# A change to a kernel

A Trainium2 kernel in raw Bass. Each change is traced through the code before it is run; then its result is given, and at the end why.

## The inputs

From the reference program:

~~~python
kernel_name = 'mk_conv_attn_hybrid_d2_conv_nchw512_r2_44bffa'
~~~

The reference program's inputs, by name, type and shape:

~~~text
x: float32 [4, 256, 32, 32]
L0_conv_wq: float32 [32, 256]
L0_conv_wk: float32 [32, 256]
L0_conv_wv: float32 [256, 256]
L0_conv_gamma: float32 [1]
L1_attn_gn_scale: float32 [256]
L1_attn_gn_bias: float32 [256]
L1_attn_w_qkv: float32 [256, 768]
L1_attn_b_qkv: float32 [768]
L1_attn_w_proj: float32 [256, 256]
L1_attn_b_proj: float32 [256]
L1_ffn_Wr: float32 [256, 8]
L1_ffn_br: float32 [8]
L1_ffn_W1: float32 [8, 256, 1024]
L1_ffn_b1: float32 [8, 1024]
L1_ffn_W2: float32 [8, 1024, 256]
L1_ffn_b2: float32 [8, 256]
~~~

## The kernel

This version passes the check below. Parts that the changes do not touch are left out, as marked.

~~~python
from contextlib import ExitStack
import numpy as np
import concourse.bass as bass
from concourse import mybir
F32 = mybir.dt.float32
F32R = mybir.dt.float32r
I32 = mybir.dt.int32
ALU = mybir.AluOpType
ACT = mybir.ActivationFunctionType
AX = mybir.AxisListType
P = 128
B, C, N = 4, 256, 1024
CT = C // P
NB = N // P
HALF = 512
D = 32
# ... lines 17 to 19 left out
E, H = 8, 1024
KC = H // P
TB = B * NB
TILES = TB + E - 1
# ... lines 24 to 35 left out
    def __init__(self, eng, sem, base=0):
        self.eng, self.sem, self.base, self.n = eng, sem, base, 0
# ... lines 38 to 42 left out
def raw(ap):
    return ap.bitcast(F32)
def flat(bank_pair):
    return bank_pair.rearrange("p a n -> p (a n)")
# ... lines 47 to 58 left out
class Phase:
    def __init__(self, nc, ctx, tag):
        self.nc, self.ctx, self.tag = nc, ctx, tag
    def sb(self, name, shape, dt=F32):
        return self.ctx.enter_context(self.nc.sbuf_tensor(self.tag + name, shape, dt))
    def ps(self, name, shape):
        return self.ctx.enter_context(self.nc.psum_tensor(self.tag + name, shape, F32))
# ... lines 66 to 70 left out
def layer_norm(nc, st, done, lnt, res, mv, var, rstd, tmp, blocks=range(NB)):
    some = slice(blocks[0], blocks[-1] + 1)
# ... lines 73 to 76 left out
        last = nc.vector.tensor_scalar(lnt[:, j, :], res[:, j, :], mv[:, j, 0:1], rstd[:, j:j + 1],
                                       ALU.subtract, ALU.mult)
    last.then_inc(done, 1)
def moments(nc, st, mv, bst, pause, blocks=range(NB), done=None):
    st.wait()
    nc.vector.memset(pause[:, :], 0.0)
    for j in blocks:
        aggregate = nc.vector.bn_aggr(mv[:, j, :], bst[:, j, :])
        if done is not None and j == NB - 1:
            aggregate.then_inc(done, 1)
# ... lines 87 to 90 left out
        last = nc.tensor.transpose(dst[:, j // 4, j % 4 * P:(j % 4 + 1) * P], blocks(j), ident[:, :])
# ... lines 92 to 103 left out
class Heads:
# ... lines 105 to 110 left out
        self.mrow = [self.sb(f"mrow_{x}", [NB, P], F32R) for x in ("hi", "lo")]
# ... lines 112 to 116 left out
    def sb(self, name, shape, dt=F32):
        return self.memory.enter_context(self.nc.sbuf_tensor("s_" + name, shape, dt, side="right"))
# ... lines 119 to 124 left out
    def load(self, sp, io, t, j):
# ... lines 126 to 128 left out
        for st, parts in zip(self.stk[s], ((q_hi, q_lo, q_hi), (k_hi, k_hi, k_lo))):
            for r, part in enumerate(parts):
                sp.dma_start(raw(st[r * D:(r + 1) * D, :]), part).then_inc(self.stack_in[s], 16)
        sp.dma_start(self.vh[s][:, :, :],
                     io["v_scr"][:, bass.ds(h, 1)].rearrange("p o (j d) -> p (o j) d", d=D)).then_inc(self.stack_in[s], 16)
    def maxima(self, pe, ps_m, g, s, nb, first=False):
        n_st, m_st = self.stk[s]
        for half in range(2):
# ... lines 137 to 141 left out
        for half in range(2):
# ... lines 143 to 145 left out
    def least(self, dve, t, j, first=False):
# ... lines 147 to 151 left out
    def max_turn(self, pe, dst, ident, t, j):
        pe.wait_ge(self.v_mh, SLOTS * t + j + 1)
        self.nc.tensor.transpose(dst[0:NB, 0:P], self.nmaxes[:, :], ident[:, :]).then_inc(self.pe_maxt, 1)
    def row_hi(self, act, src, t, j, first=False):
# ... lines 156 to 159 left out
    def row_lo(self, dve, src, t, j):
        dve.wait_ge(self.a_mrow, SLOTS * t + j + 1)
        self.nc.vector.tensor_tensor(self.mrow[1][:, :], src[0:NB, 0:P], raw(self.mrow[0][:, :]), ALU.subtract).then_inc(self.v_mrow, 1)
    def max_rows(self, sp, t, j):
        sp.wait_ge(self.v_mrow, SLOTS * t + j + 1)
        for part in range(2):
            sp.dma_start(raw(self.stk[j % SLOTS][0][STACK + part:STACK + part + 1, :]),
                         raw(self.mrow[part][:, :])).then_inc(self.maxrow_in[j % SLOTS], 16)
def conv_phase(nc, io, keep, hd):
    with ExitStack() as ctx:
        ph = Phase(nc, ctx, "a_")
        sb, ps, sem = ph.sb, ph.ps, ph.sems
        ident, gmat = keep["ident"], sb("gmat", [P, P])
        w_qk0, w_v0 = sb("w_qk0", [P, CT, 2 * D]), sb("w_v0", [P, CT, C])
        w_qk1, w_v1 = sb("w_qk1", [P, CT, 4, P]), sb("w_v1", [P, CT, C])
        w_qk1s = [sb(f"w_qk1_{x}", [P, CT, 4, P], F32R) for x in ("hi", "lo")]
        w_v1s = [sb(f"w_v1_{x}", [P, CT, C], F32R) for x in ("hi", "lo")]
        b_qk1, gnw = sb("b_qk1", [P, 4]), sb("gnw", [P, CT, 2])
        b_v1, b_pr, gamma = sb("b_v1", [P, C]), sb("b_pr", [P, C]), sb("gamma", [P, 1])
        x_c, x_t = sb("x_c", [P, CT, N]), [sb(f"x_t{k}", [P, NB, C]) for k in range(2)]
        res, lnt = [sb(f"res{k}", [P, NB, C]) for k in range(2)], sb("lnt", [P, NB, C])
# ... lines 181 to 185 left out
        expd = sb("expd", [P, NB, N])
        hi0, lo0 = sb("conv_hi", [2 * D, N], F32R), sb("conv_lo", [2 * D, N], F32R)
        hi = [sb(f"head_hi{s}", [P, N], F32R) for s in range(2)]
        lo = [sb(f"head_lo{s}", [P, N], F32R) for s in range(2)]
# ... lines 190 to 198 left out
        ps_e = [ps(f"ps_e{k}", [P, 2, HALF]) for k in range(2)]
# ... lines 200 to 205 left out
        spilled, v_stored = [sem(f"spilled{s}") for s in range(2)], hd.v_stored
# ... lines 207 to 212 left out
        v_lo, v_v1, v_sums, g_res = sem("v_lo", "v_v1", "v_sums", "g_res")
# ... lines 214 to 217 left out
        w2_hi = sb("w2_hi", [P, PIECE], F32R)
        w2_in, w2_lo_out = [sem(f"w2_in{k}") for k in range(2)], [sem(f"w2_lo_out{k}") for k in range(2)]
        w2_hi_out, g_whi, g_wlo = sem("w2_hi_out", "g_whi", "g_wlo")
# ... lines 221 to 227 stand in the diff
            (w_v1[:, :, :], io["w_v1"].rearrange("(t p) m -> p t m", p=P)),
            (b_qk1[:, :], io["b_qk1"]), (gnw[:, :, :], io["gnw"]),
            (b_v1[:, :], io["b_v1"].partition_broadcast(P)),
# ... lines 231 to 234 left out
        with nc.Block(no_gpsimd_drain=True) as block:
            @block.sync
            def _(sp):
                def image_in(b):
                    sp.dma_start(x_c[:, :, :], io["x_c"][b].rearrange("(t p) n -> p t n", p=P)).then_inc(xc_in, 16)
                def stacks(b):
# ... lines 241 to 245 left out
                    for st, parts in ((n_st, (k_hi, k_lo, k_hi)), (m_st, (q_hi, q_hi, q_lo))):
                        for r, part in enumerate(parts):
                            sp.dma_start(raw(st[r * D:(r + 1) * D, :]), raw(part)).then_inc(stack_in, 16)
                def max_rows(b):
                    sp.wait_ge(a_mrow, b + 1)
                    for part in range(2):
                        sp.dma_start(raw(stk[b % 2][0][STACK + part:STACK + part + 1, :]),
                                     raw(mrow[part * NB:(part + 1) * NB, :])).then_inc(maxrow_in, 16)
# ... lines 254 to 257 left out
                def heads_out(b):
                    for it in range(4):
                        g, k = it // 2, it % 2
# ... lines 261 to 269 stand in the diff
                    sp.dma_start(io["v_scr"][:, b * NH:(b + 1) * NH].rearrange("p h x -> p (h x)"),
                                 vhead[:, :, :, :].rearrange("p h j d -> p (h j d)")).then_inc(v_stored, 16)
                sp.dma_start(w_qk0[:, :, :], io["w_qk0"].rearrange("(t p) m -> p t m", p=P)).then_inc(qk0_in, 16)
                for half, arrived in enumerate((xc_half_in, xc_in)):
# ... lines 274 to 283 left out
                for b in range(B):
                    if b == 2:
                        for s in range(2):
                            sp.wait_ge(spilled[s], 64)
# ... lines 288 to 300 left out
                for s in range(2):
                    sp.wait_ge(spilled[s], 64 * B)
            @block.gpsimd
            def _(pool):
# ... lines 305 to 312 left out
                def w2_split(n):
# ... lines 314 to 320 left out
                    nc.gpsimd.tensor_tensor(w2_raw[:, k, :].bitcast(F32R), w2_raw[:, k, :], raw(w2_hi[:, :]), ALU.subtract).then_inc(g_wlo, 1)
                    pool.dma_start(io["w2_scr"][0, e][:, cols], raw(w2_hi[:, :])).then_inc(w2_hi_out, 16)
# ... lines 323 to 334 left out
                for b in range(B):
# ... lines 336 to 340 left out
                    for n, (normed, count, rows) in enumerate(parts):
                        pool.wait_ge(normed, count)
                        nc.gpsimd.tensor_tensor(r[:, rows, :], r[:, rows, :], lnt[:, rows, :], ALU.add).then_inc(g_res, 1)
# ... lines 344 to 346 left out
                    nc.gpsimd.tensor_tensor(r[:, :, :], r[:, :, :], over_blocks(b_pr[:, :], NB), ALU.add).then_inc(g_res, 1)
# ... lines 348 to 356 left out
            def _(act):
                def project(b):
# ... lines 359 to 361 left out
                    nc.scalar.activation(hi0[:, :], flat(ps_m[0:2 * D]), ACT.Copy).then_inc(a_hi0, 1)
# ... lines 363 to 373 left out
                def exponentials(b, after):
                    for m in range(NB):
# ... lines 376 to 378 left out
                        nc.scalar.activation(expd[:, m, :], flat(ps_e[m % 2]), ACT.Exp).then_inc(a_exp, 1)
                        if after and 1 <= m <= PIECES:
                            values_piece(b + 1, m - 1)
                def heads_in(b):
# ... lines 383 to 388 left out
                    for t in range(CT):
                        for h, done in ((h_hi, a_hhi), (h_c, a_h)):
                            nc.scalar.activation(h[:, t, :], flat(ps_e[t]), ACT.Identity,
# ... lines 392 to 400 stand in the diff
                    values_piece(0, n)
                act.wait_ge(consts_in, all_consts)
                nc.scalar.activation(w_qk1s[0][:, :, :, :].rearrange("p t g m -> p (t g m)"),
# ... lines 404 to 406 left out
                for b in range(-1, B):
                    if b >= 1:
                        heads_in(b - 1)
                    if b + 1 < B:
# ... lines 411 to 413 left out
                        exponentials(b + 1, after=(b + 2 < B))
                heads_in(B - 1)
            @block.tensor
            def _(pe):
# ... lines 418 to 454 left out
                def max_turn(b):
# ... lines 456 to 460 left out
                    nc.tensor.transpose(turned_max, raw(msplit[:, :]), ident[:, :]).then_inc(pe_maxt, 1)
# ... lines 462 to 487 left out
                def norms(b, part):
                    if part == 0:
                        pe.wait_ge(v_ln, b + 1)
                        for t in range(CT):
                            turn(nc, ps_e[t], lambda j: lnt[:, j, t * P:(t + 1) * P], ident).then_inc(pe_lnt, 1)
                    else:
                        if b + 2 < B:
                            pe.wait_ge(v_max, 2 * (NB * (b + 2) + part))
                        else:
                            pe.wait_ge(hd.v_max, 2 * (part if b < B - 1 else NB))
                        pe.wait_ge(*((v_gst, 2 * b + 2), (v_gdev, b + 1))[part - 1])
                        nc.tensor.matmul(sums, gmat[:, :], (mvc[:, :, 0], gw[:, :])[part - 1], start=True, stop=True).then_inc(pe_gn, 1)
                        pe.wait_ge(v_sums, 2 * b + part)
                def heads_qk(b, it):
                    pe.wait_ge(a_hhi, 2 * b + 2)
                    if it < CT:
                        pe.wait_ge(a_h, 2 * b + it + 1)
                    if b == 0 and it == 0:
                        pe.wait_ge(v_wlo, 2)
                    if it >= 2:
                        pe.wait_ge(v_lo, 4 * b + it - 1)
                    products = ((0, h_hi), (1, h_hi), (0, h_lo))
                    for i, (w, h) in enumerate(products):
                        if i == 2 and it == 0:
                            pe.wait_ge(v_hlo, 2 * b + 2)
                        for half in range(2):
                            for t in range(CT):
                                last = nc.tensor.matmul(ps_e[it % 2][:, half, :], w_qk1s[w][:, t, it, :],
# ... lines 516 to 518 left out
                def heads_v(b, q):
                    pe.wait_ge(v_lo, 4 * b + 3 + q)
                    for j in range(4):
                        toks = slice((4 * q + j) * P, (4 * q + j + 1) * P)
                        products = [(h[:, t, toks], w_v1s[w][:, t, :]) for h, w in ((h_hi, 0), (h_hi, 1), (h_lo, 0)) for t in range(CT)]
                        for i, (h, w) in enumerate(products):
                            last = nc.tensor.matmul(ps_e[q][:, j // 2, j % 2 * C:(j % 2 + 1) * C], h, w,
                                                    start=(i == 0), stop=(i == len(products) - 1))
                    last.then_inc(pe_v1, 1)
                def turn_half(half):
                    pe.wait_ge(*((v_lnh, 1), (v_ln, B))[half])
                    if half == 0:
# ... lines 531 to 537 stand in the diff
                        if g % NB == 0:
                            pe.wait_ge(*hd.loaded(hd.stack_in, 16 * STACK_DMAS, 0, g // NB))
                        if g == 0:
# ... lines 541 to 554 left out
                for b in range(-1, B):
                    for j in range(NB if b >= 0 else 0):
                        outputs(b, j)
                        if b:
                            for part, n in precedes.get(j, ()):
                                part(b - 1, n)
# ... lines 561 to 584 left out
                done = NB
# ... lines 586 to 598 left out
            def _(dve):
# ... lines 600 to 606 left out
                def project(b):
                    dve.wait_ge(a_hi0, b + 1)
                    nc.vector.tensor_tensor(lo0[:, :], flat(ps_m[0:2 * D]), raw(hi0[:, :]), ALU.subtract).then_inc(v_lo0, 1)
# ... lines 610 to 614 left out
                def split_max(b):
# ... lines 616 to 623 left out
                    nc.vector.tensor_tensor(msplit[:, NB:2 * NB], nmaxes[:, :], raw(msplit[:, 0:NB]), ALU.subtract).then_inc(v_split, 1)
                def residual(b, j):
# ... lines 626 to 634 left out
                    nc.vector.scalar_tensor_tensor(res[b % 2][:, j, :], ps_v[:, j % 2, 0:C], rg[:, :], x_t[b % 2][:, j, :],
                                                   ALU.mult, ALU.add).then_inc(v_res0, 1)
                    dve.wait_ge(v_res0, NB * b + j + 1)
                    st.did(nc.vector.bn_stats(bst[:, j, :], res[b % 2][:, j, :]))
                def norm_half(half):
                    b, blocks = B - 1, HALVES[half]
                    moments(nc, st, mv, bst, pause, blocks)
                    st.wait()
                    if half == 0:
                        dve.wait_ge(g_res, 2 * b - 1)
                    layer_norm(nc, st, (v_lnh, v_ln)[half], lnt, res[b % 2], mv, var, rstd, tmp, blocks)
# ... lines 646 to 651 left out
                def norms(b, part):
# ... lines 653 to 668 left out
                    elif part == 1:
# ... lines 670 to 672 left out
                        nc.vector.tensor_tensor(gdev[:, :], mvc[:, :, 0], mg[:, :], ALU.subtract).then_inc(v_gd1, 1)
# ... lines 674 to 676 left out
                        nc.vector.tensor_tensor(gw[:, :], gdev[:, :], mvc[:, :, 1], ALU.add).then_inc(v_gdev, 1)
                    else:
                        dve.wait_ge(pe_gn, 2 * b + 2)
                        nc.vector.tensor_scalar(var[:, 0:CT], sums, GN_EPS, None, ALU.add).then_inc(v_sums, 1)
# ... lines 681 to 686 left out
                        nc.vector.tensor_tensor(gab[:, 1, :], gnw[:, :, 1], tmp[:, 0:CT], ALU.subtract).then_inc(v_gab, 1)
                def split_weights():
                    for n, (w, s) in enumerate(((w_qk1, w_qk1s), (w_v1, w_v1s))):
                        flat_w = lambda x: x[:, :, :, :].rearrange("p t g m -> p (t g m)") if n == 0 else x[:, :, :].rearrange("p t m -> p (t m)")
                        dve.wait_ge(a_whi, n + 1)
                        nc.vector.tensor_tensor(flat_w(s[1]), flat_w(w), raw(flat_w(s[0])), ALU.subtract).then_inc(v_wlo, 1)
                def split_h(b):
                    for t in range(CT):
                        dve.wait_ge(a_hhi, 2 * b + t + 1)
                        dve.wait_ge(a_h, 2 * b + t + 1)
                        if b:
                            dve.wait_ge(pe_v1, 2 * b)
# ... lines 699 to 706 stand in the diff
                        dve.wait_ge(v_stored, 16 * b)
                    nc.vector.tensor_tensor(vhead[:, :, 4 * q:4 * q + 4, :].rearrange("p h j d -> p j h d"),
                                            flat(ps_e[q]).rearrange("p (j h d) -> p j h d", h=NH, d=D),
                                            b_v1[:, :].rearrange("p (o h d) -> p o h d", o=1, d=D).to_broadcast([P, 4, NH, D]),
                                            ALU.add).then_inc(v_v1, 1)
# ... lines 712 to 726 left out
                for b in range(B):
                    for j in range(NB):
                        if b:
                            for part, n in precedes.get(j, ()):
                                part(b - 1, n)
                        if b + 1 < B and not (b and j == NB - 1):
                            block_max(b + 1, j)
                            if j == NB - 1:
                                split_max(b + 1)
# ... lines 736 to 749 stand in the diff
                        project(b + 2)
                norm_half(1)
                hd.row_lo(dve, ps_v[:, 0, :], 0, 0)
                done = NB
                for n in range(3):
                    norms(B - 1, n)
                    more = TAIL_BLOCKS.get(("norms", n), 0)
                    head_blocks(done, more)
                    done += more
                split_h(B - 1)
                for n in range(4):
                    heads_qk(B - 1, n)
                    more = TAIL_BLOCKS.get(("qk", n), 0)
                    head_blocks(done, more)
                    done += more
                for n in range(2):
                    heads_v(B - 1, n)
def head_phase(nc, io, keep, sems, hd):
    with ExitStack() as ctx:
        ph = Phase(nc, ctx, "h_")
        sb, ps, sem = ph.sb, ph.ps, ph.sems
        HEADS = B * NH
        ident, ones = keep["ident"], sb("ones", [P, D])
        hd.slots(range(EARLY, SLOTS))
        stk, vh = hd.stk, hd.vh
        expd = sb("expd", [P, NB, N])
# ... lines 776 to 780 left out
        ps_m, ps_e = keep["ps_v0"], [keep["ps_v1"], ps("ps_e1", [P, 2, HALF])]
# ... lines 782 to 801 left out
        with nc.Block(no_gpsimd_drain=True) as block:
            @block.sync
            def _(sp):
                sp.dma_start(ones[:, :], io["allones"][:, 0:D]).then_inc(ones_in, 16)
                def head(t, j, first=False, left=SLOTS):
# ... lines 807 to 809 left out
                    if not first:
# ... lines 811 to 814 left out
                        if j == 2:
                            sp.dma_start(raw(keep["w2_hi"][:, bass.ds(t, 1)]).rearrange("p o k m -> p (o k m)"),
                                         io["w2_scr"][0, bass.ds(t, 1)].rearrange("o p m -> (o p) m")).then_inc(sems["w_in"], 16)
                            sp.dma_start(keep["w2_rest"][:, bass.ds(t, 1)].rearrange("p o k m -> p (o k m)"),
                                         io["w2"][bass.ds(t, 1)][:, :, SPLIT * C:KC * C].rearrange("o p m -> (o p) m")).then_inc(sems["w_in"], 16)
# ... lines 820 to 831 left out
            def _(pool):
                for s in range(EARLY, SLOTS):
                    nc.gpsimd.memset(raw(stk[s][1][STACK:ROWS, :]), 1.0).then_inc(g_set, 1)
                    pool.wait_ge(g_set, s - EARLY + 1)
                nc.gpsimd.memset(padding[:, 0:C], 0.0).then_inc(g_zero, 1)
                pool.dma_start(padding[:, C:C + 1].bitcast(I32), io["pad_id"]).then_inc(pad_in, 16)
# ... lines 838 to 840 left out
                def head(t, j, first=False, left=SLOTS):
# ... lines 842 to 844 left out
                    for m in range(1, ADDED):
# ... lines 846 to 851 left out
                        nc.gpsimd.tensor_tensor(total[:, :], (expd[:, 0, :] if m == 1 else total[:, :]), expd[:, m, :],
                                                ALU.add).then_inc(g_add, 1)
                stream(pool, head)
            @block.scalar
            def _(act):
# ... lines 857 to 861 left out
                def head(t, j, first=False, left=SLOTS):
                    h = SLOTS * t + j
                    for m in range(NB):
# ... lines 865 to 869 left out
                        nc.scalar.activation(expd[:, m, :], flat(ps_e[m % 2]), ACT.Exp, scale=SCALE).then_inc(a_exp, 1)
# ... lines 871 to 876 left out
                def values_in(i):
                    act.wait_ge(sems["pe_vt"], i + 1)
                    nc.scalar.activation(vals_c[:, i, :], flat(ps_m), ACT.Copy).then_inc(sems["a_vt"], 1)
# ... lines 880 to 882 left out
            def _(pe):
                nc.tensor.transpose(ps_o[1][:, 0:P], ident[:, :], ident[:, :]).then_inc(pe_ot, 1)
                nc.tensor.transpose(ps_o[1][:, 0:P], ident[:, :], ident[:, :]).then_inc(pe_sum, 1)
# ... lines 886 to 928 left out
                def head(t, j, first=False, left=SLOTS):
# ... lines 930 to 936 left out
                    def step_maxima(i):
                        ahead = 1 if i < 2 else 2
# ... lines 939 to 979 left out
            def _(dve):
# ... lines 981 to 992 left out
                def head(t, j, first=False, left=SLOTS):
                    h = SLOTS * t + j
                    for i in range(NB):
                        ahead = 1 if i < 2 else 2
# ... lines 997 to 1009 left out
READY_IMAGES = 2
READY = READY_IMAGES * NB - (E - 1)
SCANNED = 1
class Schedule:
    def __init__(self, nc, ctx):
        def sb(name, shape, dt=F32):
            return ctx.enter_context(nc.sbuf_tensor("tab_" + name, shape, dt))
        self.nc = nc
        self.v_step, self.v_experts, self.v_start = (ctx.enter_context(nc.semaphore(n)) for n in
# ... lines 1019 to 1023 left out
        self.over = self.tiled[:, 0:TB, :].rearrange("p t e -> p (t e)").rearrange("p (e t) -> p e t", t=TB)
# ... lines 1025 to 1035 left out
        over = self.over[:, :, 0:n]
# ... lines 1037 to 1088 left out
def rows_out(pool, io, keep, sems, b, which=range(NB)):
    done = sems["last_scattered" if b == B - 1 else "ready_scattered" if b < READY_IMAGES else "scattered"]
# ... lines 1091 to 1096 left out
def output_phase(nc, io, keep, sems):
    with ExitStack() as ctx:
        ph = Phase(nc, ctx, "c_")
        sb, ps, sem = ph.sb, ph.ps, ph.sems
        ident, b_rt, w_pr, w_rt, vals_t, lnt = (keep[n] for n in ("ident", "b_rt", "w_pr", "w_rt", "vals_t", "lnt"))
# ... lines 1102 to 1108 left out
        pos, prior = keep["pos"], keep["prior"]
# ... lines 1110 to 1120 left out
        t_stored, g_ids = sem("t_stored", "g_ids")
# ... lines 1122 to 1129 left out
        with nc.Block(no_gpsimd_drain=True) as block:
# ... lines 1131 to 1273 left out
            def _(dve):
# ... lines 1275 to 1280 left out
                def residual(b, q):
# ... lines 1282 to 1285 left out
                    nc.vector.tensor_tensor(half, flat(ps_v[q]).rearrange("p (j c) -> p j c", c=C), half, ALU.add).then_inc(v_res1, 1)
# ... lines 1287 to 1303 left out
                def router(b):
                    dve.wait_ge(pe_rtt, b + 1)
                    nc.vector.tensor_tensor(logits[:, :, :].rearrange("p (q a) e -> p q a e", a=2),
                                            ps_r[:, QUARTER:HALF].rearrange("p (a q x) -> p q a x", a=2, x=D)[:, :, :, 0:E],
                                            b_rt[:, :].rearrange("p (o u e) -> p o u e", o=1, u=1).to_broadcast([P, 4, 2, E]),
                                            ALU.add).then_inc(v_rt, 1)
# ... lines 1310 to 1317 left out
                def positions(b):
# ... lines 1319 to 1327 left out
                    nc.vector.tensor_tensor(prior[:, b + 1, :], prior[:, b, :], counted[:, :, NB - 1], ALU.add).then_inc(v_prior, 1)
# ... lines 1329 to 1352 left out
def expert_phase(nc, io, keep, sems):
    with ExitStack() as ctx:
        def sb(name, shape, dt=F32):
            return ctx.enter_context(nc.sbuf_tensor(name, shape, dt))
        def ps(name, shape):
            return ctx.enter_context(nc.psum_tensor(name, shape, F32))
        def sem(name):
            return ctx.enter_context(nc.semaphore(name))
        w2_hi, w2_lo, w2_rest, prior = keep["w2_hi"], keep["w2_lo"], keep["w2_rest"], keep["prior"]
        ident = keep["ident"]
        b1_t, b2_all = keep["b1_t"], keep["res0"]
        pad_pos = sb("pad_pos", [P, E], I32)
        schedule = keep["schedule"]
        start_i, texp_i, v_start, v_experts = schedule.start_i, schedule.texp_i, schedule.v_start, schedule.v_experts
# ... lines 1367 to 1381 stand in the diff
        v_xs, v_biased, v_rows, v_ys = sem("v_xs"), sem("v_biased"), sem("v_rows"), sem("v_ys")
        pe_xs, pe_hid, pe_ys = sem("pe_xs"), sem("pe_hid"), sem("pe_ys")
        a_gelu, a_hi, v_lo = sem("a_gelu"), sem("a_hi"), sem("v_lo")
        all_consts = 16 * len(TABLE_CONSTS)
        PAIRS = (TILES - 3) // 2
        EARLY_PAIRS = (READY - 3) // 2
        def pairs(eng, tile, first, end):
            with eng.Fori(first, end) as p:
                tile(2 * p + 1, parity=1)
                tile(2 * p + 2)
        def ends(tile):
# ... lines 1393 to 1399 stand in the diff
        with nc.Block() as block:
            @block.sync
            def _(sp):
                def load(i, k):
                    row = sp.value_load(start_i[0:1, bass.ds(i, 1)], min_val=0, max_val=E * REGION - P)
                    sp.dma_start(xs[k][:, :], io["xs_scr"][bass.ds(row, P), :]).then_inc(xs_in, 16)
                def weights(i, k):
                    e = sp.value_load(texp_i[0:1, bass.ds(i, 1)], min_val=0, max_val=E - 1)
                    sp.wait_ge(pe_hid, i - 1)
                    sp.dma_start(w1_now[k], io["w1"][bass.ds(e, 1)].rearrange("o (t p) m -> p (o t) m", p=P)).then_inc(w1_in[k], 16)
                def tokens(i, k):
                    sp.wait_ge(pe_xs, i - 1)
                    sp.wait_ge(g_taken, i - 1)
                    sp.wait_ge(xs_in, 16 * i)
                    load(i, k)
                def loads(first, end):
                    with sp.Fori(first, end) as p:
                        for k in range(2):
                            tokens(2 * p + 2 + k, k)
# ... lines 1419 to 1426 stand in the diff
                sp.wait_ge(v_start, 2)
                sp.wait_ge(v_experts, 2)
                loads(EARLY_PAIRS, PAIRS)
                tokens(TILES - 1, (TILES - 1) % 2)
                weights(TILES - 1, 0)
            @block.gpsimd
            def _(pool):
# ... lines 1434 to 1436 left out
                pool.wait_ge(sems["zeroed"], 16)
                def hold(n):
# ... lines 1439 to 1448 stand in the diff
                    nc.gpsimd.tensor_copy(ids[:, bass.ds(i, 1)], xs[k][:, C:C + 1].bitcast(I32)).then_inc(g_taken, 1)
                    pool.wait_ge(g_taken, i + 1)
                    hold(4)
# ... lines 1452 to 1482 stand in the diff
                        take(2 * p + k + 3, 1 - k)
                        done(2 * p + k)
# ... lines 1485 to 1491 stand in the diff
                dve.wait_ge(v_pad, 1)
                def expert(i):
                    return dve.value_load(texp_i[0:1, bass.ds(i, 1)], min_val=0, max_val=E - 1)
                def biased(i, k):
                    e = expert(i)
                    dve.wait_ge(pe_hid, i + 1)
                    blocks = flat(ps_h[k]).rearrange("p (k n) -> p k n", n=P)
                    nc.vector.tensor_tensor(blocks, blocks,
                                            b1_t[:, bass.ds(e, 1), :].rearrange("p o (k n) -> p (o k) n", n=1).to_broadcast([P, KC, P]),
                                            ALU.add).then_inc(v_biased, 1)
                def tokens(i):
                    dve.wait_ge(pe_xs, i + 1)
                    nc.vector.tensor_copy(xs_c[:, :, :], ps_x[:, 0:C].rearrange("p (t n) -> p t n", t=CT)).then_inc(v_xs, 1)
# ... lines 1505 to 1526 stand in the diff
                dve.wait_ge(bias_in, 32)
                tokens(0)
                biased(0, 0)
                tokens(1)
                rest(0, 0)
# ... lines 1532 to 1542 stand in the diff
                pe.wait_ge(sems["w_in"], 32 * E)
                def tokens(i, k):
                    pe.wait_ge(xs_in, 16 * i + 16)
                    for t in range(CT):
                        last = nc.tensor.transpose(ps_x[:, t * P:(t + 1) * P], xs[k][:, t * P:(t + 1) * P], ident[:, :])
                    last.then_inc(pe_xs, 1)
                def first_layer(i, k, nth, first=False):
                    pe.wait_ge(w1_in[k], 16 * nth)
# ... lines 1551 to 1558 left out
                def second_layer(i, k, first=False):
                    e = pe.value_load(texp_i[0:1, bass.ds(i, 1)], min_val=0, max_val=E - 1)
                    if not first:
                        pe.wait_ge(v_ys, i)
                    else:
                        pe.wait_ge(sems["lo_in"], 16 * E)
                    of = lambda w, c: w[:, bass.ds(e, 1), c, :].rearrange("p o n -> p (o n)")
                    pe.wait_ge(a_hi, i + 1)
                    for c in range(SPLIT):
                        for w in (w2_hi, w2_lo):
                            nc.tensor.matmul(ps_y[:, 0:C], hid_hi[k][:, c, :], of(w, c), start=(c == 0 and w is w2_hi), stop=False)
                    for c in range(SPLIT, KC):
                        nc.tensor.matmul(ps_y[:, 0:C], hid_t[k][:, c, :], of(w2_rest, c - SPLIT), start=False, stop=False)
                    pe.wait_ge(v_lo, i + 1)
# ... lines 1573 to 1575 left out
                def tile(i, parity=0, nth=1, first=False, next_tile=True, ahead=True):
                    if next_tile:
                        first_layer(i + 1, 1 - parity, nth, first)
                    if ahead:
                        tokens(i + 2, parity)
                    second_layer(i, parity, first)
                tokens(0, 0)
                pe.wait_ge(v_experts, 1)
                first_layer(0, 0, 1, first=True)
                tokens(1, 1)
                tile(0, first=True)
                for some in ((0, EARLY_PAIRS), (EARLY_PAIRS, PAIRS)):
                    if some[0]:
                        pe.wait_ge(v_experts, 2)
                    with pe.Fori(*some) as p:
                        tile(2 * p + 1, parity=1, nth=p + 2)
                        tile(2 * p + 2, nth=p + 2)
                tile(TILES - 2, parity=1, nth=TILES // 2 + 1, ahead=False)
                tile(TILES - 1, next_tile=False, ahead=False)
            @block.scalar
            def _(act):
                def gelu(i, k, first=False):
# ... lines 1598 to 1600 left out
                    nc.scalar.activation(hid_t[k].rearrange("p k n -> p (k n)"), flat(ps_h[k]), ACT.Gelu).then_inc(a_gelu, 1)
                    act.wait_ge(a_gelu, i + 1)
                    nc.scalar.activation(hid_hi[k][:, :, :], hid_t[k][:, 0:SPLIT, :], ACT.Copy).then_inc(a_hi, 1)
                def tile(i, parity=0, first=False, next_tile=True, ahead=True):
# ... lines 1605 to 1611 stand in the diff
                ends(tile)
def program(nc, io):
    for n, shape in (("qk_scr", [2, 2, B * NH, D, N]),
                     ("v_scr", [P, B * NH, NB * D]), ("r_scr", [B, N, C]), ("t_scr", [B * N + P, C]), ("xs_scr", [E * REGION, C + 1]),
                     ("w2_scr", [2, E, P, SPLIT * C])):
        io[n] = nc.dram_tensor(n, shape, F32, kind="Internal").ap()
    with ExitStack() as ctx:
        def kept(names):
            return {n: ctx.enter_context(nc.sbuf_tensor(n, shape, F32)) for n, shape in names}
        keep = kept((("ident", [P, P]), ("res0", [P, NB, C])))
# ... lines 1622 to 1624 left out
        sems = {n: ctx.enter_context(nc.semaphore(n)) for n in (
# ... lines 1626 to 1635 left out
        keep["token_id"] = ctx.enter_context(nc.sbuf_tensor("token_id", [P, TB], I32))
        until_turned = ctx.enter_context(ExitStack())
        keep["vals_t"] = until_turned.enter_context(nc.sbuf_tensor("vals_t", [P, B * CT, NB, P], F32))
# ... lines 1639 to 1649 left out
def kernel(**inputs):
# ... lines 1651 to 1658 left out
    part = _np.arange(P)
# ... lines 1660 to 1682 left out
    feed, io = {}, {}
# ... lines 1684 to 1686 left out
        io[name] = nc.dram_tensor(f"in_{name}", a.shape, _mybir.dt.from_np(a.dtype), kind="ExternalInput").ap()
# ... lines 1688 to 1692 left out
~~~

## The check

Each version is built for the chip and then run in the instruction-level simulator with its race detector on. The run must end, and the outputs must be finite and agree with the reference within bounds. A version can fail by a data race, a semaphore race, a deadlock, NaN or inf, wrong values, a read of memory that it has not written, or a refusal by the build. The simulator fills memory that was never written with NaN and refuses most reads of bytes that still belong to an earlier tile.

## Change 1, to the kernel above

~~~diff
--- before.py
+++ after.py
@@ -221,7 +221,11 @@
         HEAD_BLOCKS = (1, 1, 1, 1, 1, 1, 2, 0)
         TAIL_BLOCKS = {("norms", 2): 2, ("qk", 0): 1, ("qk", 1): 1, ("qk", 2): 1, ("qk", 3): 1}
         assert sum(HEAD_BLOCKS) == NB and NB + sum(TAIL_BLOCKS.values()) == LEAD
-        HALVES = (range(0, NB // 2), range(NB // 2, NB))
+        HALVES = (range(0, NB - 1), range(NB - 1, NB))
+        def spill(b, it):
+            if b == B - 1 and it >= 2:
+                return tuple(expd[:, 2 * (it - 2) + part, :].bitcast(F32R) for part in range(2))
+            return hi[it % 2][:, :], lo[it % 2][:, :]
         consts = [
             (ident[:, :], io["ident"]), (gmat[:, :], io["gmat"]),
             (w_qk1[:, :, :, :], io["w_qk1"].rearrange("(t p) g m -> p t g m", p=P)),
@@ -261,9 +265,9 @@
                         if b == B - 1 and it == 0:
                             hd.max_rows(sp, 0, 0)
                         sp.wait_ge(v_lo, 4 * b + it + 1)
-                        for part, s in enumerate((hi, lo)):
+                        for part, s in enumerate(spill(b, it)):
                             sp.dma_start(io["qk_scr"][k, part, b * NH + g * HG:b * NH + (g + 1) * HG].rearrange("h d n -> (h d) n"),
-                                         raw(s[it % 2][:, :])).then_inc(spilled[it % 2], 16)
+                                         raw(s)).then_inc(spilled[it % 2], 16)
                     if b + 2 < B:
                         max_rows(b + 2)
                     sp.wait_ge(v_v1, 2 * b + 2)
@@ -392,9 +396,9 @@
                                                  scale=gab[:, 0, t:t + 1], bias=gab[:, 1, t:t + 1]).then_inc(done, 1)
                     for it in range(4):
                         act.wait_ge(pe_qk1, 4 * b + it + 1)
-                        if b or it >= 2:
+                        if (b or it >= 2) and not (b == B - 1 and it >= 2):
                             act.wait_ge(spilled[it % 2], 64 * b + 32 * (it // 2))
-                        nc.scalar.activation(hi[it % 2][:, :], flat(ps_e[it % 2]), ACT.Identity,
+                        nc.scalar.activation(spill(b, it)[0], flat(ps_e[it % 2]), ACT.Identity,
                                              bias=b_qk1[:, it:it + 1]).then_inc(a_hi, 1)
                 project(0)
                 for n in range(PIECES):
@@ -531,7 +535,7 @@
                         pe.wait_ge(v_v1, 2 * (B - 1))
                     for t in range(CT):
                         for j in HALVES[half]:
-                            last = nc.tensor.transpose(ps_e[t][:, half, j % 4 * P:(j % 4 + 1) * P], lnt[:, j, t * P:(t + 1) * P], ident[:, :])
+                            last = nc.tensor.transpose(ps_e[t][:, j // 4, j % 4 * P:(j % 4 + 1) * P], lnt[:, j, t * P:(t + 1) * P], ident[:, :])
                         last.then_inc(pe_lnh, 1)
                 def head_blocks(first, n):
                     for g in range(first, first + n):
@@ -699,8 +703,8 @@
                         nc.vector.tensor_tensor(h_lo[:, t, :], h_c[:, t, :], raw(h_hi[:, t, :]), ALU.subtract).then_inc(v_hlo, 1)
                 def heads_qk(b, it):
                     dve.wait_ge(a_hi, 4 * b + it + 1)
-                    nc.vector.scalar_tensor_tensor(lo[it % 2][:, :], flat(ps_e[it % 2]), b_qk1[:, it:it + 1],
-                                                   raw(hi[it % 2][:, :]), ALU.add, ALU.subtract).then_inc(v_lo, 1)
+                    nc.vector.scalar_tensor_tensor(spill(b, it)[1], flat(ps_e[it % 2]), b_qk1[:, it:it + 1],
+                                                   raw(spill(b, it)[0]), ALU.add, ALU.subtract).then_inc(v_lo, 1)
                 def heads_v(b, q):
                     dve.wait_ge(pe_v1, 2 * b + q + 1)
                     if b:
@@ -736,14 +740,14 @@
                         if b == B - 1:
                             head_blocks(sum(HEAD_BLOCKS[:j]), HEAD_BLOCKS[j])
                         residual(b, j)
+                        if b == B - 1 and j == HALVES[0][-1]:
+                            norm_half(0)
                         if b:
                             for part, n in follows.get(j, ()):
                                 part(b - 1, n)
                             if b + 1 < B and j == NB - 2:
                                 block_max(b + 1, NB - 1)
                                 split_max(b + 1)
-                        if b == B - 1 and j == NB // 2 + 1:
-                            norm_half(0)
                     if b + 1 < B:
                         first_norm(b)
                     if b + 2 < B:
@@ -1367,15 +1371,16 @@
         xs, xs_c, w1_now = keep["xs"], sb("xs_c", [P, CT, P]), first_weights(keep)
         hid_t = [sb(f"hid{k}", [P, KC, P]) for k in range(2)]
         hid_hi, hid_lo = ([sb(f"hid_{x}{k}", [P, SPLIT, P], F32R) for k in range(2)] for x in ("hi", "lo"))
-        ys = sb("ys", [P, C])
-        ids, id_in, id_out = sb("ids", [P, TILES], I32), sb("id_in", [P, 1], I32), sb("id_out", [P, 1], I32)
+        ys = [sb(f"ys{k}", [P, C]) for k in range(2)]
+        ids = sb("ids", [P, TILES], I32)
+        id_in, id_out = ([sb(f"{n}{k}", [P, 1], I32) for k in range(2)] for n in ("id_in", "id_out"))
         t_rows, pause = [sb(f"t_rows{k}", [P, C]) for k in range(2)], sb("pause", [P, 5])
         ps_h = [ps(f"ps_h{k}", [P, 2, HALF]) for k in range(2)]
         ps_x, ps_y = ps("ps_x", [P, HALF]), ps("ps_y", [P, HALF])
         consts_in, bias_in = sems["table_in"], sems["bias_in"]
         scattered, last_scattered = sems["scattered"], sems["last_scattered"]
         xs_in, g_taken = sems["xs_in"], sem("g_taken")
-        t_in, out_stored, g_ids = sem("t_in"), sem("out_stored"), sem("g_ids")
+        t_in, out_stored, g_ids = [sem(f"t_in{k}") for k in range(2)], sem("out_stored"), sem("g_ids")
         g_pause, padded = sem("g_pause"), sem("padded")
         v_pad = sem("v_pad")
         w1_in = [sems[f"w1_in{k}"] for k in range(2)]
@@ -1393,7 +1398,6 @@
             tile(TILES - 2, parity=1, ahead=False)
             tile(TILES - 1, next_tile=False, ahead=False)
         def pad_rows(eng, experts):
-            eng.wait_ge(v_pad, 1)
             for e in experts:
                 row = eng.value_load(pad_pos[0:1, e:e + 1], min_val=0, max_val=E * REGION - P)
                 eng.dma_start(io["xs_scr"][bass.ds(row, P), :], keep["padding"][:, :]).then_inc(padded, 16)
@@ -1419,8 +1423,12 @@
                             weights(2 * p + 2 + k, k)
                 e = sp.value_load(texp_i[0:1, 1:2], min_val=0, max_val=E - 1)
                 sp.dma_start(w1_now[1], io["w1"][bass.ds(e, 1)].rearrange("o (t p) m -> p (o t) m", p=P)).then_inc(w1_in[1], 16)
-                pad_rows(sp, range(0, E // 2))
-                loads(0, EARLY_PAIRS)
+                sp.wait_ge(v_pad, 1)
+                for i in range(2, READY - 1):
+                    tokens(i, i % 2)
+                    weights(i, i % 2)
+                    pad_rows(sp, range(i - 2, i - 1))
+                pad_rows(sp, range(READY - 3, E))
                 sp.wait_ge(padded, 16 * E)
                 sp.wait_ge(scattered, 16 * (B - 1 - READY_IMAGES) * NB)
                 sp.wait_ge(last_scattered, 16 * NB)
@@ -1439,10 +1447,10 @@
                     nc.gpsimd.tensor_tensor(pause[:, n:n + 1], pause[:, 0:1], pause[:, 0:1], ALU.add)
                 def gather(k):
                     pool.indirect_dma_start(t_rows[k][:, :], None, io["t_scr"][:, :],
-                                            bass.IndirectOffsetOnAxis(ap=id_in[:, :], axis=0)).then_inc(t_in, 16)
-                def scatter():
-                    pool.indirect_dma_start(io["out"][:, :], bass.IndirectOffsetOnAxis(ap=id_out[:, :], axis=0),
-                                            ys[:, :], None).then_inc(out_stored, 16)
+                                            bass.IndirectOffsetOnAxis(ap=id_in[k][:, :], axis=0)).then_inc(t_in[k], 16)
+                def scatter(k):
+                    pool.indirect_dma_start(io["out"][:, :], bass.IndirectOffsetOnAxis(ap=id_out[k][:, :], axis=0),
+                                            ys[k][:, :], None).then_inc(out_stored, 16)
                 def take(i, k):
                     pool.wait_ge(xs_in, 16 * i + 16)
                     hold(3)
@@ -1452,31 +1460,27 @@
                 def results(i, k, after=0):
                     pool.wait_ge(v_ys, i + 1)
                     hold(1)
-                    nc.gpsimd.tensor_copy(id_out[:, :], ids[:, bass.ds(i, 1)]).then_inc(g_ids, 1)
+                    nc.gpsimd.tensor_copy(id_out[k][:, :], ids[:, bass.ds(i, 1)]).then_inc(g_ids, 1)
                     if not after:
-                        nc.gpsimd.tensor_copy(id_in[:, :], ids[:, bass.ds(i + 2, 1)]).then_inc(g_ids, 1)
+                        nc.gpsimd.tensor_copy(id_in[k][:, :], ids[:, bass.ds(i + 2, 1)]).then_inc(g_ids, 1)
                     pool.wait_ge(g_ids, 2 * i + 4 - after)
                     hold(2)
-                    scatter()
+                    scatter(k)
                     if not after:
                         gather(k)
-                def done(i, after=0):
+                def done(i):
                     pool.wait_ge(out_stored, 16 * i + 16)
-                    if not after:
-                        pool.wait_ge(t_in, 16 * i + 48)
                 def first_rows(i):
-                    nc.gpsimd.tensor_copy(id_in[:, :], ids[:, i:i + 1]).then_inc(g_ids, 1)
+                    nc.gpsimd.tensor_copy(id_in[i][:, :], ids[:, i:i + 1]).then_inc(g_ids, 1)
                     pool.wait_ge(g_ids, i + 1)
                     gather(i)
                 take(0, 0)
                 first_rows(0)
                 take(1, 1)
                 rows_out(pool, io, keep, sems, B - 1, range(0, 4))
-                pool.wait_ge(t_in, 16)
                 first_rows(1)
                 take(2, 0)
                 rows_out(pool, io, keep, sems, B - 1, range(4, NB))
-                pool.wait_ge(t_in, 32)
                 with pool.Fori(0, PAIRS) as p:
                     for k in range(2):
                         results(2 * p + k, k)
@@ -1485,7 +1489,7 @@
                 for i in range(TILES - 3, TILES):
                     after = max(i + 3 - TILES, 0)
                     results(i, i % 2, after)
-                    done(i, after)
+                    done(i)
             @block.vector
             def _(dve):
                 nc.vector.tensor_copy(pad_pos[:, :], prior[:, B, :]).then_inc(v_pad, 1)
@@ -1505,22 +1509,22 @@
                 def rest(i, k):
                     dve.wait_ge(a_hi, i + 1)
                     nc.vector.tensor_tensor(hid_lo[k][:, :, :], hid_t[k][:, 0:SPLIT, :], raw(hid_hi[k][:, :, :]), ALU.subtract).then_inc(v_lo, 1)
-                def result(i, k, first=False):
+                def result(i, k, nth, first):
                     e = expert(i)
-                    dve.wait_ge(t_in, 16 * i + 16)
+                    dve.wait_ge(t_in[k], 16 * nth + 16)
                     nc.vector.tensor_tensor(t_rows[k][:, :], t_rows[k][:, :], b2_all[:, bass.ds(e, 1), :].rearrange("p o n -> p (o n)"),
                                             ALU.add).then_inc(v_rows, 1)
                     dve.wait_ge(pe_ys, i + 1)
                     if not first:
-                        dve.wait_ge(out_stored, 16 * i)
+                        dve.wait_ge(out_stored, 16 * i - 16)
                     dve.wait_ge(v_rows, i + 1)
-                    nc.vector.tensor_tensor(ys[:, :], ps_y[:, 0:C], t_rows[k][:, :], ALU.add).then_inc(v_ys, 1)
-                def tile(i, parity=0, first=False, next_tile=True, ahead=True):
+                    nc.vector.tensor_tensor(ys[k][:, :], ps_y[:, 0:C], t_rows[k][:, :], ALU.add).then_inc(v_ys, 1)
+                def tile(i, parity=0, nth=0, first=False, next_tile=True, ahead=True):
                     if next_tile:
                         biased(i + 1, 1 - parity)
                     if ahead:
                         tokens(i + 2)
-                    result(i, parity, first)
+                    result(i, parity, nth, first)
                     if next_tile:
                         rest(i + 1, 1 - parity)
                 dve.wait_ge(v_experts, 1)
@@ -1532,11 +1536,15 @@
                 tile(0, first=True)
                 for n in range(2):
                     schedule.late(dve, keep, prior[:, B, :], n)
-                    tile(n + 1, parity=1 - n)
-                pairs(dve, tile, 1, EARLY_PAIRS)
-                dve.wait_ge(v_experts, 2)
-                pairs(dve, tile, EARLY_PAIRS, PAIRS)
-                ends(tile)
+                    tile(n + 1, parity=1 - n, nth=n, first=(n == 0))
+                for some in ((1, EARLY_PAIRS), (EARLY_PAIRS, PAIRS)):
+                    if some[0] == EARLY_PAIRS:
+                        dve.wait_ge(v_experts, 2)
+                    with dve.Fori(*some) as p:
+                        tile(2 * p + 1, parity=1, nth=p)
+                        tile(2 * p + 2, nth=p + 1)
+                tile(TILES - 2, parity=1, nth=TILES // 2 - 1, ahead=False)
+                tile(TILES - 1, nth=TILES // 2, next_tile=False, ahead=False)
             @block.tensor
             def _(pe):
                 pe.wait_ge(consts_in, all_consts)
@@ -1605,7 +1613,6 @@
                     if next_tile:
                         gelu(i + 1, 1 - parity, first)
                 act.wait_ge(v_experts, 1)
-                pad_rows(act, range(E // 2, E))
                 gelu(0, 0, first=True)
                 tile(0, first=True)
                 pairs(act, tile, 0, PAIRS)
~~~

### Trace

1. Hunks in order.
- `HALVES` becomes 0..6 and 7. `spill(b, it)` names `expd` slices for the last image, it 2 and 3, else `hi`/`lo`.
- SP `heads_out` sends `spill(b, it)`; same `spilled` counts.
- ACT writes `spill(b, it)[0]` and skips its `spilled` wait for b=3, it>=2.
- PE `turn_half` picks bank `j // 4` of `ps_e[t]`.
- DVE `heads_qk` uses `spill`; `norm_half(0)` moves to just after `residual(3, 6)`.
- Expert phase: `ys`, `id_in`, `id_out` and `t_in` become pairs.
- `pad_rows` loses its wait; SP does all eight pads, interleaved with unrolled loads; ACT does none.
- Pool drops its `t_in` waits.
- DVE `result` takes `nth`, and its `out_stored` wait drops by 16.

2. Is `expd` free when ACT writes it at b=3, it=2? That write follows `act.wait_ge(pe_qk1, 4 * b + it + 1)`, which is 15. PE issues `heads_qk(3, 2)` after `outputs(3, 0..7)`, since image 3's heads come after the j loop. The Trainium skill (TensorE: Matmul & The Clock Gate) says matmuls start and complete in program order, so the 15th `pe_qk1` increment follows every PE read of `expd`. ACT's own exponentials fed those reads. The WAR is ordered.

3. Slices: it=2 gives expd 0 and 1, it=3 gives 2 and 3, so there is no overlap among them. Each is [P, 1024], matching `flat(ps_e[..])`. Are they legal? ACT and DVE write SBUF with the F32R bitcast, and the DMA reads them back through `raw`. DVE `in1` is `raw(spill(b, it)[0])` in SBUF and its other tensor is in PSUM, so only one tensor input is in PSUM. Both fp32-sized outputs are aligned.

4. Does the skipped `spilled` wait leave another writer exposed? At b=3, it=0 the wait is 192, three images of 64 each, which covers `hi[0]`/`lo[0]`. For it=2 neither buffer is touched. DVE writes `expd[:, 1, :]` after `a_hi` 15, ordered behind PE through ACT. Now the it=0 and it=2 transfers may be in flight together on `spilled[0]`. The Trainium skill (DMA: Bandwidth & Descriptors) warns that an intermediate wait could then be met by the wrong transfer. Printed waits at that stage are only `sp.wait_ge(spilled[s], 64 * B)`, a full total of 256: 4 images times 4 DMAs times 16. That also keeps `expd` alive until the phase ends. Waits in lines 288-300 are not shown.

5. `turn_half(0)` now writes blocks 0..3 to bank 0 and 4..6 to bank 1; `turn_half(1)` writes block 7 to bank 1, columns 384..511. Could bank 1 still be in use? The half==0 branch contains `pe.wait_ge(v_v1, 2 * (B - 1))`, 6, and each `v_v1` comes from DVE reading `flat(ps_e[q])`, both banks. So both are drained. Every block lands once, at the same address as before. A transpose into bank 1 may clear bits but not data, and nothing accumulates there. The DVE statistics lines are hidden; a read of bank 0 after half 0 would find it complete, and bank 1 is complete only after half 1, as before.

6. Does the moved `norm_half(0)` find its inputs? At j=6, `residual(3, 6)` has issued `st.did(bn_stats(bst[:, 6, :]))`; `moments` begins with `st.wait()` and reads blocks 0..6. The wait `g_res >= 2*b - 1` = 5 is two increments each for images 0 and 1 and the first of image 2, which is Pool's add reading `lnt`. `norm_half(1)` then writes `lnt` block 7 only, disjoint from PE and Pool reads of 0..6. If Pool's hidden `parts` still used 0..3 and 4..7, the second wait on `v_ln` would still cover 4..7.

7. Cycle check: PE's `turn_half(0)` waits for `v_lnh`, which now needs `outputs(3, 6)`. Its call site is in lines left out; a call before `outputs(3, 6)` would hang. The printed loop begins with outputs and precedes, and nothing there shows such a call. `norm_half(0)` also now precedes `follows` at 6; PE's `v_v1` 6 can come later from those without DVE waiting on PE's turn.

8. Expert constants: TILES=39, READY=9, EARLY_PAIRS=3, PAIRS=18. SP's new loop has i=2..7, as `loads(0, 3)` did, with pads 0..5, then 6 and 7: eight pads, `padded` 128. At i=2, waits are `pe_xs>=1`, `g_taken>=1`, `xs_in>=32`, `pe_hid>=1`; at i=7, `pe_hid>=6`, that is first_layer(5) inside PE tile(4). That needs loads up to 5, weights 5 and `v_ys` 3, none of which needs a pad. Tile 8 onwards waits for `padded` on SP itself. No cycle.

9. Do later pads overlap early loads? `pad_pos` copies final `prior[:, B, :]`, past each expert's rows. Early tiles are 16 blocks less 7 partial ones = 9 full tiles, lying below the final counts. SP still has `sp.wait_ge(v_pad, 1)` before its `pad_pos` reads, and ACT no longer reads them.

10. `t_in[k]` counts. Tile 0: nth 0, wait 16. Tile 1: n=0, parity 1, wait 16. Tile 2: n=1, parity 0, nth 1, wait 32. In the loop at p=10, tile 21 has nth 10 and tile 22 nth 11, equal to i//2. Tile 37 has 19-1=18, tile 38 has 19. All equal i//2. Gather(i+2) is issued after `v_ys >= i+1`, and DVE waited on gather i before that, so each semaphore has one transfer in flight.

11. `id_in[k]` rewrite in `results(i)`: its last reader, gather i, landed before DVE's `v_ys` i+1. `first_rows(1)` uses `id_in[1]`, so it cannot disturb gather 0. `g_ids`: i=0 wants 4 (2+2); i=37 has 76+1=77 and wants 77; i=38 wants 78. Correct.

12. `ys[k]` at tile i needs scatter i-2 landed: `out_stored >= 16*i - 16`. Tile 2 waits 16, tile 3 waits 32, tile 38 waits 592 = 37 scatters, 0..36. Could scatter i-1 fill part of that count? Pool's `done(i)` waits 16i+16 before `results(i+1)`, so scatters never overlap. Tiles 0 and 1 use fresh buffers under `first`. `id_out[k]` is protected by the same `done`.

13. Space: one extra 1 KiB `ys` and two small index tiles; the total cannot be formed. Unrolling SP adds value loads; the Trainium skill does not say how many registers a sequencer can hold, so this remains open.

14. Weighing: no fault follows from printed lines. The riskiest new access is ACT's write into `expd[:, 0, :]`, closed by `act.wait_ge(pe_qk1, 4 * b + it + 1)`. Residual risk lies in the hidden PE call site of `turn_half(0)`, and in space and registers. The forecast is a pass.

Verdict before the run: it passes the check (chance of passing: 82 in 100).

### Result

The version passed the check. It also gave the right result on a Trainium2 chip.

## Why change 1 passed

A near version failed with a data race:

~~~text
RaceCondition: Single-core race (core 0)
WRITE(out_tokens) without proper synchronization with prior op WRITE(out_tokens) that updates out_stored1 to 288, but this WRITE only waited on out_stored1 >= 272. Both are SDMA packets (numbered per (queue, engine) ring, over the whole run, in the order their producers registered them): prior is packet #186 on SWDGE queue 0 (qPoolDynamic) engine 0; current is packet #188 on SWDGE queue 0 (qPoolDynamic) engine 0: same ring (engine 0), but no packet from #186 up to (not including) #188 carries DMB or WB, and a bit on the later packet itself orders nothing before it. Remedy: DMB or WB on the ear [cut]
[cut]
~~~

From that version to this one (the hunks that bear on the fault; 2 others are left out):

~~~diff
--- before.py
+++ after.py
@@ -1381,6 +1381,5 @@
         scattered, last_scattered = sems["scattered"], sems["last_scattered"]
         xs_in, g_taken = sems["xs_in"], sem("g_taken")
-        t_in, out_stored = ([sem(f"{n}{k}") for k in range(2)] for n in ("t_in", "out_stored"))
-        g_ids = sem("g_ids")
+        t_in, out_stored, g_ids = [sem(f"t_in{k}") for k in range(2)], sem("out_stored"), sem("g_ids")
         g_pause, padded = sem("g_pause"), sem("padded")
         v_pad = sem("v_pad")
@@ -1452,5 +1451,5 @@
                 def scatter(k):
                     pool.indirect_dma_start(io["out"][:, :], bass.IndirectOffsetOnAxis(ap=id_out[k][:, :], axis=0),
-                                            ys[k][:, :], None).then_inc(out_stored[k], 16)
+                                            ys[k][:, :], None).then_inc(out_stored, 16)
                 def take(i, k):
                     pool.wait_ge(xs_in, 16 * i + 16)
@@ -1470,4 +1469,6 @@
                     if not after:
                         gather(k)
+                def done(i):
+                    pool.wait_ge(out_stored, 16 * i + 16)
                 def first_rows(i):
                     nc.gpsimd.tensor_copy(id_in[i][:, :], ids[:, i:i + 1]).then_inc(g_ids, 1)
@@ -1485,9 +1486,9 @@
                         results(2 * p + k, k)
                         take(2 * p + k + 3, 1 - k)
+                        done(2 * p + k)
                 for i in range(TILES - 3, TILES):
                     after = max(i + 3 - TILES, 0)
                     results(i, i % 2, after)
-                for k in range(2):
-                    pool.wait_ge(out_stored[k], 16 * ((TILES + 1 - k) // 2))
+                    done(i)
             @block.vector
             def _(dve):
@@ -1515,14 +1516,14 @@
                                             ALU.add).then_inc(v_rows, 1)
                     dve.wait_ge(pe_ys, i + 1)
-                    if not isinstance(nth, int) or nth:
-                        dve.wait_ge(out_stored[k], 16 * nth)
+                    if not first:
+                        dve.wait_ge(out_stored, 16 * i - 16)
                     dve.wait_ge(v_rows, i + 1)
                     nc.vector.tensor_tensor(ys[k][:, :], ps_y[:, 0:C], t_rows[k][:, :], ALU.add).then_inc(v_ys, 1)
-                def tile(i, parity=0, nth=0, next_tile=True, ahead=True):
+                def tile(i, parity=0, nth=0, first=False, next_tile=True, ahead=True):
                     if next_tile:
                         biased(i + 1, 1 - parity)
                     if ahead:
                         tokens(i + 2)
-                    result(i, parity, nth)
+                    result(i, parity, nth, first)
                     if next_tile:
                         rest(i + 1, 1 - parity)
~~~

The easiest place to break was the doubled `ys`. With two result buffers, scatters i and i+1 could be in flight together, and both write `io["out"]` through run-time row indices.

This version orders them on Pool. `done(i)` executes `pool.wait_ge(out_stored, 16 * i + 16)` before `results(i + 1)` can issue the next scatter. One shared counter is therefore sound, because only one scatter is outstanding. DVE's `16 * i - 16` frees `ys[k]`.

The near version had `out_stored[k]` and no `done`. Its message names two writes of `out_tokens`: the prior raises `out_stored1` to 288, the current is ordered only after 272. 288 is the eighteenth odd scatter, i=35. Before `v_ys` for tile 35, DVE waited for 16 * 17 = 272, so the current write is likely scatter 36, which never waited for 35. Per-parity waits protected the buffers but not the output.

The deciding rule is in the message: the same ring alone does not order the writes. The Trainium skill (DMA: Bandwidth & Descriptors) agrees that only the full completion semaphore does. Whether the row indices really coincide is not shown. The near version on a chip: not run.

The trace in hindsight. The forecast was right. Step 12 decided it: it saw that "Pool's done(i) waits 16i+16 before `results(i+1)`, so scatters never overlap", though it used this for the semaphore count and did not name the writes to `io["out"]` as the hazard. Recounted: 39 tiles, nth 18 and 19 at tiles 37 and 38, `g_ids` 77 and 78, and 592 = 37 scatters all agree.

Steps 2, 6, 7 and 9 leaned on left-out lines: PE's call sites, Pool's `parts`, and how the final counts are formed. Step 13 left space and registers open. The pass settles that the build accepts them and that `turn_half(0)` does not hang.

To carry over. When a staging buffer in front of indirect scatters is doubled, check the order of the writes to the shared destination as well as the reuse of each buffer. Per-buffer semaphores do not order scatter i before scatter i+1.
